# A change to a kernel

A Trainium2 kernel in raw Bass. Each change is traced through the code before it is run; then its result is given, and at the end why.

## The inputs

The reference program's inputs, by name, type and shape:

~~~text
L0_attn_hidden_states: float32 [1, 1024, 512]
L0_attn_wq: float32 [512, 512]
L0_attn_bq: float32 [512]
L0_attn_wk: float32 [512, 512]
L0_attn_bk: float32 [512]
L0_attn_wv: float32 [512, 512]
L0_attn_bv: float32 [512]
L0_attn_wl: float32 [512, 512]
L0_attn_bl: float32 [512]
L0_ffn_gate: float32 [8, 16]
L0_ffn_kernel: float32 [512, 512]
L0_ffn_bias: float32 [512]
L0_ffn_lora_A: float32 [16, 32, 512]
L0_ffn_lora_B: float32 [16, 512, 32]
L0_ffn_lora_A_shared: float32 [32, 512]
L0_ffn_lora_B_shared: float32 [512, 32]
L0_c: float32 [1, 512]
L0_wmod: float32 [512, 3072]
~~~

## The kernel

This version passes the check below. Parts that the changes do not touch are left out, as marked.

~~~python
from contextlib import ExitStack
import concourse.bass as bass
from concourse import mybir
F32 = mybir.dt.float32
F32R = mybir.dt.float32r
ALU = mybir.AluOpType
ACT = mybir.ActivationFunctionType
AX_X = mybir.AxisListType.X
AX_XY = mybir.AxisListType.XY
P = 128
BANKS = 8
BANK = 512
EPS = 1e-5
V_FIRST = 3
GATE_FLOOR = 0.25
def bank_plan(NB, IC, NHG, NS):
    last = NS - 1
    uses = [("h_t", i, "a") for i in range(IC)]
    uses += [("mod_attn", 0, "v")]
    uses += [("wq_t", i, "v") for i in range(IC)]
    uses += [("h_t", IC + i, "a") for i in range(IC)]
    uses += [("q", i, "a") for i in range(IC)]
    uses += [("wk_t", i, "v") for i in range(IC)]
    uses += [("q", IC + i, "a") for i in range(IC)]
    uses += [("wv_t", i, "v") for i in range(IC)]
    uses += [("k", i, "a") for i in range(2)]
    uses += [("mod_ffn", 0, "v"), ("gate_attn", 0, "v"), ("gate_ffn", 0, "v")]
    uses += [("k", i, "a") for i in range(2, 2 * IC)]
    uses += [("v", i, "a") for i in range(V_FIRST)]
    for s in range(NS):
        uses += [("scores", s, "a")]
        if s % 2 and s // 2 + V_FIRST < 2 * IC:
            uses += [("v", s // 2 + V_FIRST, "a")]
    uses += [("as_t", 0, "a"), ("bs_t", 0, "a")]
    uses += [("b_t", i, "a") for i in range(IC)]
    uses += [("a_eff", i, "a") for i in range(IC // 2)]
    uses += [("ctx", s, "v") for s in range(NS)]
    uses += [("ctx_t", i, "v") for i in range(NHG // 2)]
    uses += [("b_eff", 0, "a")]
    uses += [("ctx_t", i, "v") for i in range(NHG // 2, NHG)]
    uses += [("b_eff", 1, "a"), ("h2_t", 0, "a"), ("h2_t", 1, "a")]
    for j in range(NB):
        if 0 < j < NB - 1:
            uses += [("h2_t", j + 1, "a")]
        uses += [("ax", j, "v"), ("out", j, "v")]
    return uses
def adaln_block(nc, x, wq, bq, wk, bk, wv, bv, gate, kern, bias, lora_a, lora_b, lora_as, lora_bs, cond, wmod, out):
    tokens, hid = x.shape[1], x.shape[2]
    lora_n, rank = lora_a.shape[0], lora_a.shape[1]
    D = 16
    H = hid // D
    NB = tokens // P
    IC = hid // P
    HALF = 2
    SLOT = NB // HALF
    NHG = H // 4
    GB = BANK // (HALF * H)
    NS = P // GB
    NCH = NS // 2
    CH = 2 * BANK
    RCH = CH // H
    SCALE = float(D) ** -0.5
    W = IC * hid
    NBH = NB // 2
    KERN_AT = NS // 2 - 2
    assert NB == 8 and IC == 4 and H == 32 and gate.shape[0] == NB and lora_n * rank == hid and rank == 32
    NG = P // rank
    uses = bank_plan(NB, IC, NHG, NS)
    use_no = {(s, i): u for u, (s, i, _) in enumerate(uses)}
    with ExitStack() as ctx:
        def sb(name, cols, dt=F32):
            return ctx.enter_context(nc.sbuf_tensor(name, [P, cols], dt))
        def sem(name):
            return ctx.enter_context(nc.semaphore(name))
        KB = 1024
        area = -(-nc.sbuf_base // 32) * 32
        sb("area", 192 * KB // 4)
        def at(name, kb, cols, dt=F32):
            return nc.alloc_sbuf_tensor_at(name, [P, cols], dt, offset=area + kb * KB)[:]
        N = NB * hid
        x_r = at("x", 0, N)
        h_full = at("h_full", 16, N)
        wm_attn_r = at("wm_attn", 32, 2 * W)
        wq_nat_r = at("wq_nat", 48, W)
        diag = at("diag", 0, SLOT * H * P)
        h2_hi = at("h2_hi", 0, N, F32R)
        h2_lo = at("h2_lo", 16, N, F32R)
        b_hi_r = at("b_hi", 32, N, F32R)
        b_lo_r = at("b_lo", 48, N, F32R)
        q_r = at("q", 64, N)
        wk_nat_r = at("wk_nat", 80, W)
        wv_nat_r = at("wv_nat", 88, W)
        k2_r = at("k2", 64, HALF * H * P)
        p_t = at("p_t", 64, HALF * H * P)
        xn2_r = at("xn2", 64, N)
        h2_full = at("h2_full", 80, N)
        wm_rest_r = at("wm_rest", 96, 4 * W)
        k_r = at("k", 112, N)
        sreg = at("s", 96, HALF * H * P)
        b_cat_r = at("b_cat", 96, N)
        kern_nat = at("kern_nat", 112, W)
        b_raw_r = at("b_raw", 120, 2 * hid)
        wA_hi = at("wA_hi", 128, W, F32R)
        wA_lo = at("wA_lo", 136, W, F32R)
        b_t_r = at("b_t", 128, W)
        a_cat_r = at("a_cat", 136, IC * NB * 2 * rank)
        wk_hi = at("wk_hi", 144, W, F32R)
        wk_lo = at("wk_lo", 152, W, F32R)
        v_r = at("v", 144, N)
        xres = at("xres", 144, N)
        hT_hi = at("hT_hi", 160, N, F32R)
        hT_lo = at("hT_lo", 176, N, F32R)
        ctx_r = at("ctx_c", 160, N)
        la_nat_r = at("la_nat", 176, W)
        lb_nat_r = at("lb_nat", 184, W)
        kern_hi = at("kern_hi", 176, W, F32R)
        kern_lo = at("kern_lo", 184, W, F32R)
        gmix_r = sb("gmix", IC * NB // NG * P)
        b_col = sb("b_col", 3 * IC)
        ga_bc = sb("ga_bc", hid)
        gb_bc = sb("gb_bc", hid)
        bs_nat_r = sb("bs_nat", IC * rank)
        ident = sb("ident", P)
        ones = sb("ones", P)
        half_mask = sb("half_mask", HALF)
        d_mask = sb("d_mask", D)
        rank_mask = sb("rank_mask", rank)
        ga_col = sb("ga_col", H)
        gate_col = sb("gate_col", IC * NB)
        silu = sb("silu", 4 * IC)
        modc = sb("modc", 4 * IC)
        ax_parts = sb("ax_parts", 2 * P, F32R)
        bias_bc = sb("bias_bc", hid)
        stats = sb("stats", NB * 6)
        mv = sb("mv", NB * 2)
        std = sb("std", NB)
        rstd = sb("rstd", NB)
        rmax = sb("rmax", 2 * RCH)
        rsum = sb("rsum", 2 * RCH)
        rinv = sb("rinv", 2 * RCH)
        ps = ctx.enter_context(nc.psum_tensor("ps", [P, BANKS * BANK], F32))
        def chunked(reg):
            return reg.rearrange("p (c n) -> p c n", c=IC)
        x_v = xres.rearrange("p (j n) -> p j n", j=NB)
        x_hjd = xres.rearrange("p (j h d) -> p h j d", j=NB, d=D)
        xn_v = x_r.rearrange("p (j n) -> p j n", j=NB)
        xn2 = xn2_r.rearrange("p (j n) -> p j n", j=NB)
        wm_attn = chunked(wm_attn_r)
        wm_rest = chunked(wm_rest_r)
        wq_nat, wk_nat, wv_nat = chunked(wq_nat_r), chunked(wk_nat_r), chunked(wv_nat_r)
        sign_tmp = wm_rest[:, 1, 0:hid]
        q_c, k_c, v_c = (t.rearrange("p (c n) -> p c n", c=IC) for t in (q_r, k_r, v_r))
        k2_j = k2_r.rearrange("p (f n) -> p f n", f=HALF)
        diag_s = diag.rearrange("p (s n) -> p s n", s=SLOT)
        diag_g = diag.rearrange("p (m g) -> p m g", g=P)
        k2_g = k2_r.rearrange("p (n g) -> p n g", g=P)
        pT_g = p_t.rearrange("p (g n) -> p g n", g=P)
        s_rows = sreg.rearrange("p (c r t) -> p c r t", c=NCH, t=H)
        ctx_c = ctx_r.rearrange("p (h g) -> p h g", g=P)
        ctx_w = ctx_r.rearrange("p (h g) -> p g h", g=P)
        h2F = h2_full.rearrange("p (j c t) -> p j c t", j=NB, c=IC)
        gmix = gmix_r[:].rearrange("p (c n) -> p c n", c=IC)
        la_nat, lb_nat = chunked(la_nat_r), chunked(lb_nat_r)
        as_nat = ga_bc
        b_tail = ga_bc
        bs_nat = bs_nat_r[:].rearrange("p (c r) -> p c r", c=IC)
        b_t = chunked(b_t_r)
        a_cat = a_cat_r.rearrange("p (c b r) -> p c b r", c=IC, b=NB)
        b_cat, b_hi, b_lo = (t.rearrange("p (b o) -> p b o", b=NB)
                             for t in (b_cat_r, b_hi_r, b_lo_r))
        b_raw = b_raw_r.rearrange("p (q o) -> p q o", q=2)
        psum_written = sem("psum_written")
        dve_emptied = sem("dve_emptied")
# ... lines 174 to 192 left out
        k_half_in = sem("k_half_in")
        b_tail_in = sem("b_tail_in")
        b_eff_in = [sem(f"b_eff_in{b}") for b in range(NB)]
        out_sent = sem("out_sent")
# ... lines 197 to 205 left out
        kern_hi_made = sem("kern_hi_made")
# ... lines 207 to 231 left out
        kern_scaled = sem("kern_scaled")
        tail_scaled = sem("tail_scaled")
        b_scaled = sem("b_scaled")
        ones_made = sem("ones_made")
        def bank(stage, i):
            b = use_no[stage, i] % BANKS
            return ps[:, b * BANK:(b + 1) * BANK]
        def written(stage, i):
            return use_no[stage, i] + 1
        def emptied(stage, i):
            u = use_no[stage, i]
            who = uses[u][2]
            return (dve_emptied if who == "v" else act_emptied), sum(1 for w in uses[:u + 1] if w[2] == who)
        block = ctx.enter_context(nc.Block())
        @block.sync
        def _(sp):
# ... lines 248 to 253 left out
            for c in range(IC):
                sp.dma_start(wm_attn[:, c, :], wm[:, c, 0:2 * hid]).then_inc(wm_attn_in[c], 16)
            for c in range(IC):
                sp.dma_start(wq_nat[:, c, :],
# ... lines 258 to 268 left out
            sp.dma_start(b_col[:, 2 * IC:3 * IC], bv.rearrange("(p c) -> p c", c=IC),
                         allow_slow_non_contiguous=True).then_inc(b_col_in, 16)
            sp.dma_start(wm_rest, wm[:, :, 2 * hid:6 * hid]).then_inc(wm_rest_in, 16)
            sp.dma_start(wv_nat, wv.rearrange("(p c) n -> p c n", c=IC)).then_inc(wv_in, 16)
            sp.dma_start(bs_nat, lora_bs.rearrange("(c p) r -> p c r", p=P)).then_inc(lsh_in, 16)
# ... lines 274 to 279 left out
            for j in range(NB):
                if j % NBH == 0:
                    sp.wait_ge(*emptied("q", (j // NBH + 1) * IC - 1))
                sp.dma_start(diag_s[j * D:(j + 1) * D, j // HALF, :],
                             q_c[:, :, j * P:(j + 1) * P]).then_inc(q_diag_in, 16)
# ... lines 285 to 288 left out
            for j in range(NB):
                if j % NBH == 0:
                    sp.wait_ge(*emptied("k", (j // NBH + 1) * IC - 1))
                sp.dma_start(k2_j[j * D:(j + 1) * D, j % HALF, :],
                             k_c[:, :, j * P:(j + 1) * P]).then_inc(k_half_in, 16)
            sp.wait_ge(psum_written, written("v", 2 * IC - 1))
            for c in range(IC):
                sp.dma_start(lb_nat[:, c, :].rearrange("p (n r) -> p n r", r=rank),
                             lora_b[:, c * P:(c + 1) * P, :].rearrange("n p r -> p n r")).then_inc(lb_in, 16)
            sp.dma_start(la_nat, lora_a.rearrange("(c n) r i -> (n r) c i", n=NG)).then_inc(la_in, 16)
            sp.wait_ge(psum_written, written("scores", NS - 1))
            sp.wait_ge(*emptied("v", 2 * IC - 1))
            for s in range(SLOT):
                for f in range(HALF):
# ... lines 303 to 311 left out
            for r0 in (rank, 3 * rank):
                sp.dma_start(b_cat[r0:r0 + rank],
                             b_tail[shared, :].unsqueeze(1).to_broadcast([rank, NB, hid])).then_inc(b_tail_in, 16)
            for b in range(NB):
                q, r = b // NG, slice(rank * (b % NG), rank * (b % NG + 1))
                if b % NG == 0:
                    sp.wait_ge(b_scaled, q + 1)
                for r0 in (0, 2 * rank):
                    sp.dma_start(b_cat[r0:r0 + rank, b, :], b_raw[r, q, :]).then_inc(b_eff_in[b], 16)
            orow = out[0].rearrange("(j p) n -> p j n", p=P)
            for j in range(NB):
                sp.wait_ge(*emptied("out", j))
                sp.dma_start(orow[:, j, :], x_v[:, j, :]).then_inc(out_sent, 16)
            sp.wait_ge(out_sent, 16 * NB)
        @block.gpsimd
        def _(pool):
# ... lines 328 to 332 left out
            def take_lo(banks):
                for i in banks:
                    k = i // IC
                    c = slice((i % IC) * tokens + k * BANK, (i % IC) * tokens + (k + 1) * BANK)
                    pool.wait_ge(h_hi_made, i + 1)
                    nc.gpsimd.tensor_tensor(hT_lo[:, c], h_full[:, i * BANK:(i + 1) * BANK], hT_hi[:, c].bitcast(F32),
                                            ALU.subtract).then_inc(h_split, 1)
            def clear(s):
                nc.gpsimd.memset(diag_s[:, s, :], 0.0).then_inc(diag_zero, 1)
# ... lines 342 to 352 left out
            pool.wait_ge(masks_made, 1)
            nc.gpsimd.tensor_tensor(gmix.rearrange("p c (b r) -> p (c b) r", r=rank),
                                    gate_col[:].unsqueeze(2).to_broadcast([P, IC * NB, rank]),
                                    rank_mask[:].unsqueeze(1).to_broadcast([P, IC * NB, rank]),
# ... lines 357 to 369 left out
            nc.gpsimd.tensor_tensor(bias_bc[:], bias_bc[:], gb_bc[:], ALU.mult).then_inc(bias_scaled, 1)
            pool.wait_ge(*emptied("bs_t", 0))
            pool.wait_ge(normed, NCH)
            pool.wait_ge(bias_scaled, 1)
# ... lines 374 to 377 left out
            while s < NS:
                if s == KERN_AT:
                    pool.wait_ge(kern_in, 16)
                    nc.gpsimd.tensor_tensor(chunked(kern_nat), chunked(kern_nat),
                                            gb_bc[:].unsqueeze(1).to_broadcast([P, IC, hid]),
                                            ALU.mult).then_inc(kern_scaled, 1)
                n = 2 if s < NS - 2 else 1
                pool.wait_ge(*emptied("ctx", s + n - 1))
                part = ctx_c[:, :, s * GB:(s + n) * GB]
                nc.gpsimd.tensor_tensor(part, part, ga_col[:].unsqueeze(2).to_broadcast([P, H, n * GB]),
                                        ALU.mult).then_inc(ctx_gated, 1)
                s += n
            def scale_b(i):
                pool.wait_ge(*emptied("b_eff", i))
                nc.gpsimd.tensor_tensor(b_raw[:, i, :], b_raw[:, i, :], gb_bc[:], ALU.mult).then_inc(b_scaled, 1)
            scale_b(0)
            for j in range(NB):
# ... lines 395 to 402 left out
        def _(act):
            def empty(stage, i, dst, src=None):
                act.wait_ge(psum_written, written(stage, i))
                nc.scalar.activation(dst, bank(stage, i) if src is None else src, ACT.Copy).then_inc(act_emptied, 1)
            act.wait_ge(cond_in, 16)
            nc.scalar.activation(silu[:, IC:2 * IC], silu[:, 0:IC], ACT.Exp, scale=-1.0).then_inc(exp_c, 1)
            def take_hi(stage, i, hi):
                act.wait_ge(psum_written, written(stage, i))
                nc.scalar.activation(hi[:, i * BANK:(i + 1) * BANK], bank(stage, i), ACT.Copy).then_inc(w_hi_made, 1)
            def deviations(k, j0, j1):
                act.wait_ge(var_ready, k + 1)
                nc.scalar.activation(std[:, j0:j1], mv[:].rearrange("p (j s) -> p j s", s=2)[:, j0:j1, 1],
                                     ACT.Sqrt).then_inc(std_ready, 1)
            def h_t(i):
                act.wait_ge(psum_written, written("h_t", i))
                nc.scalar.activation(h_full[:, i * BANK:(i + 1) * BANK], bank("h_t", i), ACT.Identity,
                                     bias=modc[:, i % IC:i % IC + 1],
                                     scale=modc[:, IC + i % IC:IC + i % IC + 1]).then_inc(act_emptied, 1)
            def project(stage, i, dst, n):
                act.wait_ge(psum_written, written(stage, i))
                c = i % IC
                nc.scalar.activation(dst[:, c, (i // IC) * BANK:(i // IC + 1) * BANK], bank(stage, i), ACT.Identity,
                                     bias=b_col[:, n * IC + c:n * IC + c + 1]).then_inc(act_emptied, 1)
            deviations(0, 0, NBH)
            act.wait_ge(*emptied("mod_attn", 0))
            for i in range(IC):
                h_t(i)
                take_hi("wq_t", i, wA_hi)
            deviations(1, NBH, NB)
            for i in range(IC, 2 * IC):
                h_t(i)
            act.wait_ge(b_col_in, 16 * (2 * IC + 1))
            for i in range(IC):
                project("q", i, q_c, 0)
            for i in range(IC):
                take_hi("wk_t", i, wk_hi)
            for i in range(IC, 2 * IC):
                project("q", i, q_c, 0)
            for i in range(IC):
                take_hi("wv_t", i, wA_hi)
            act.wait_ge(mod_summed, 2)
            for i in range(2 * IC):
                project("k", i, k_c, 1)
            for i in range(V_FIRST):
                project("v", i, v_c, 2)
            def exp_chunk(c):
                act.wait_ge(shifted, c + 1)
                nc.scalar.activation(s_rows[:, c], s_rows[:, c], ACT.Exp, scale=SCALE).then_inc(exped, 1)
            act.wait_ge(k_half_in, 16 * NB)
            act.wait_ge(gates_ready, 1)
            for c in range(NCH):
                for s in (2 * c, 2 * c + 1):
                    empty("scores", s, sreg[:, s * BANK:(s + 1) * BANK])
                if c + V_FIRST < 2 * IC:
                    project("v", c + V_FIRST, v_c, 2)
                if c:
                    exp_chunk(c - 1)
            exp_chunk(NCH - 1)
            act.wait_ge(psum_written, written("as_t", 0))
            nc.scalar.activation(a_cat[:, :, :, rank:2 * rank],
                                 bank("as_t", 0)[:, 0:IC * rank].rearrange("p (c r) -> p c r", c=IC)
                                 .unsqueeze(2).to_broadcast([P, IC, NB, rank]), ACT.Copy).then_inc(act_emptied, 1)
            empty("bs_t", 0, b_tail[rank:2 * rank, :], bank("bs_t", 0)[0:rank, :])
            for i in range(IC):
                empty("b_t", i, b_t[:, i, :])
            for i in range(IC // 2):
                empty("a_eff", i, a_cat[:, 2 * i:2 * i + 2, :, 0:rank],
                      bank("a_eff", i).rearrange("p (c b r) -> p c b r", c=2, b=NB))
            act.wait_ge(v_diag_in, 16 * NB)
            for s in range(NS):
                act.wait_ge(psum_written, written("ctx", s))
                nc.scalar.activation(ctx_w[:, s * GB:(s + 1) * GB, :],
                                     bank("ctx", s).rearrange("p (g f h) -> p g f h", f=HALF, h=H)[:, :, 0, :],
                                     ACT.Copy, scale=half_mask[:, 0:1]).then_inc(ctx_low, 1)
                if s == KERN_AT + 4:
                    act.wait_ge(kern_scaled, 1)
                    nc.scalar.activation(kern_hi, kern_nat, ACT.Copy).then_inc(kern_hi_made, 1)
            empty("b_eff", 0, b_raw[:, 0, :])
            empty("b_eff", 1, b_raw[:, 1, :])
            def b_high_part(j):
                act.wait_ge(b_eff_in[j], 16 * 2)
                nc.scalar.activation(b_hi[:, j, :], b_cat[:, j, :], ACT.Copy).then_inc(b_hi_made, 1)
            def h2_t(j):
                act.wait_ge(psum_written, written("h2_t", j))
                for c in range(IC):
                    ins = nc.scalar.activation(h2F[:, j, c, :], bank("h2_t", j)[:, c * P:(c + 1) * P], ACT.Identity,
                                               bias=modc[:, 2 * IC + c:2 * IC + c + 1],
                                               scale=modc[:, 3 * IC + c:3 * IC + c + 1])
                    if j == 0 and c < IC - 1:
                        ins.then_inc(h2_begun, 1)
                ins.then_inc(act_emptied, 1)
            def h2_high_part(j):
                act.wait_ge(*emptied("h2_t", j))
                nc.scalar.activation(h2_hi[:, j * hid:(j + 1) * hid], h2_full[:, j * hid:(j + 1) * hid],
                                     ACT.Copy).then_inc(h2_hi_made, 1)
            deviations(2, 0, 2)
            act.wait_ge(*emptied("mod_ffn", 0))
            act.wait_ge(b_tail_in, 16 * 2)
            b_high_part(0)
            h2_t(0)
            h2_high_part(0)
            deviations(3, 2, 4)
            h2_t(1)
            for j in range(NB):
                if 0 < j < NB - 1:
                    h2_t(j + 1)
                if j >= 2:
                    act.wait_ge(psum_written, written("out", j - 2))
                act.wait_ge(psum_written, written("ax", j))
                nc.scalar.activation(ax_parts[0:2 * rank, j % 2 * P:(j % 2 + 1) * P],
                                     bank("ax", j)[0:2 * rank, 0:P], ACT.Copy).then_inc(ax_hi_made, 1)
                if j + 1 < NB:
                    h2_high_part(j + 1)
                    b_high_part(j + 1)
                if j % 2 == 0 and j + 4 < NB:
                    deviations(4 + j // 2, j + 4, j + 6)
        @block.vector
        def _(dve):
            chain = [0]
            def link(ins):
                chain[0] += 1
                ins.then_inc(dve_chain, 1)
                dve.wait_ge(dve_chain, chain[0])
            mv_v = mv[:].rearrange("p (j s) -> p j s", s=2)
            dve.wait_ge(exp_c, 1)
            link(nc.vector.tensor_scalar(silu[:, 2 * IC:3 * IC], silu[:, IC:2 * IC], 1.0, None, ALU.add))
            link(nc.vector.reciprocal(silu[:, 3 * IC:4 * IC], silu[:, 2 * IC:3 * IC]))
            nc.vector.tensor_tensor(silu[:, 2 * IC:3 * IC], silu[:, 0:IC], silu[:, 3 * IC:4 * IC],
                                    ALU.mult).then_inc(silu_ready, 1)
            def layer_norm_stats(j0, j1, x_v, arrived=None):
                for j in range(j0, j1):
                    if arrived:
                        dve.wait_ge(arrived[j], 16)
                    ins = nc.vector.bn_stats(stats[:, 6 * j:6 * j + 6], x_v[:, j, :])
                link(ins)
                for j in range(j0, j1):
                    ins = nc.vector.bn_aggr(mv_v[:, j, :], stats[:, 6 * j:6 * j + 6])
                link(ins)
                nc.vector.tensor_scalar(mv_v[:, j0:j1, 1], mv_v[:, j0:j1, 1], EPS, None, ALU.add).then_inc(var_ready, 1)
            def normalise(k, j0, j1, dst, x_v):
                dve.wait_ge(std_ready, k + 1)
                link(nc.vector.reciprocal(rstd[:, j0:j1], std[:, j0:j1]))
                for j in range(j0, j1):
                    nc.vector.tensor_scalar(dst[:, j, :], x_v[:, j, :], mv_v[:, j, 0:1], rstd[:, j:j + 1],
                                            ALU.subtract, ALU.mult).then_inc(xn_ready, 1)
            def modulation(w, arrived):
                dve.wait_ge(silu_ready, 1)
                dve.wait_ge(arrived[0], 16)
                link(nc.vector.tensor_scalar(w[:, 0], w[:, 0], silu[:, 2 * IC:2 * IC + 1], None, ALU.mult))
                for c in range(1, IC):
                    dve.wait_ge(arrived[c], 16)
                    ins = nc.vector.scalar_tensor_tensor(out=w[:, 0], in0=w[:, c],
                                                         scalar=silu[:, 2 * IC + c:2 * IC + c + 1], in1=w[:, 0],
                                                         op0=ALU.mult, op1=ALU.add)
                    if c + 1 < IC:
                        link(ins)
                ins.then_inc(mod_summed, 1)
            def mod_columns(stage, o0):
                dve.wait_ge(psum_written, written(stage, 0))
                nc.vector.tensor_copy(modc[:, o0:o0 + IC], bank(stage, 0)[:, 0:IC])
                nc.vector.tensor_scalar(modc[:, o0 + IC:o0 + 2 * IC], bank(stage, 0)[:, IC:2 * IC], 1.0, None,
                                        ALU.add).then_inc(dve_emptied, 1)
            weights_taken = [0]
            def take_lo(stage, i, hi, lo):
                weights_taken[0] += 1
                dve.wait_ge(w_hi_made, weights_taken[0])
                c = slice(i * BANK, (i + 1) * BANK)
                nc.vector.tensor_tensor(lo[:, c], bank(stage, i), hi[:, c].bitcast(F32),
                                        ALU.subtract).then_inc(dve_emptied, 1)
            def take_h_hi(i):
                c = slice((i % IC) * tokens + i // IC * BANK, (i % IC) * tokens + (i // IC + 1) * BANK)
                dve.wait_ge(*emptied("h_t", i))
                nc.vector.tensor_copy(hT_hi[:, c], h_full[:, i * BANK:(i + 1) * BANK]).then_inc(h_hi_made, 1)
            layer_norm_stats(0, NBH, xn_v, x_in)
# ... lines 577 to 603 left out
            for name, dst in (("gate_attn", ga_bc), ("gate_ffn", gb_bc)):
                dve.wait_ge(psum_written, written(name, 0))
                link(nc.vector.tensor_scalar(sign_tmp, bank(name, 0), 0.0, 2.0, ALU.is_ge, ALU.mult))
                nc.vector.scalar_tensor_tensor(out=dst[:], in0=sign_tmp, scalar=-1.0, in1=bank(name, 0),
                                               op0=ALU.add, op1=ALU.mult).then_inc(dve_emptied, 1)
                dve.wait_ge(*emptied(name, 0))
                link(nc.vector.tensor_scalar(dst[:], dst[:], GATE_FLOOR, None, ALU.max))
                ins = nc.vector.scalar_tensor_tensor(out=dst[:], in0=sign_tmp, scalar=-1.0, in1=dst[:],
# ... lines 612 to 623 left out
            def row_max(c):
                b = c % 2
                dve.wait_ge(*emptied("scores", 2 * c + 1))
                m = rmax[:, b * RCH:(b + 1) * RCH]
                link(nc.vector.tensor_reduce(m, s_rows[:, c], AX_X, ALU.max))
                nc.vector.tensor_tensor(s_rows[:, c], s_rows[:, c], m.unsqueeze(2).to_broadcast([P, RCH, H]),
                                        ALU.subtract).then_inc(shifted, 1)
            def row_sum(c):
                b = c % 2
                dve.wait_ge(exped, c + 1)
                link(nc.vector.tensor_reduce(rsum[:, b * RCH:(b + 1) * RCH], s_rows[:, c], AX_X, ALU.add))
                if c >= 2:
                    dve.wait_ge(normed, c - 1)
                nc.vector.reciprocal(rinv[:, b * RCH:(b + 1) * RCH], rsum[:, b * RCH:(b + 1) * RCH]).then_inc(inv_ready, 1)
# ... lines 638 to 641 left out
            def turn(c):
                dve.wait_ge(normed, c + 1)
                nc.vector.transpose(p_t[:, c * CH:(c + 1) * CH], sreg[:, c * CH:(c + 1) * CH]).then_inc(turned, 1)
# ... lines 645 to 649 left out
            for s in range(NS):
                dve.wait_ge(ctx_low, s + 1)
                dst = ctx_w[:, s * GB:(s + 1) * GB, :]
                nc.vector.scalar_tensor_tensor(
                    out=dst, in0=bank("ctx", s).rearrange("p (g f h) -> p g f h", f=HALF, h=H)[:, :, 1, :],
                    scalar=half_mask[:, 1:2], in1=dst, op0=ALU.mult, op1=ALU.add).then_inc(dve_emptied, 1)
                if s == KERN_AT + 4:
                    dve.wait_ge(kern_hi_made, 1)
                    nc.vector.tensor_tensor(kern_lo, kern_nat, kern_hi.bitcast(F32),
                                            ALU.subtract).then_inc(kern_split, 1)
            dve.wait_ge(x_again, 16)
            for i in range(NHG):
                dve.wait_ge(psum_written, written("ctx_t", i))
                dst = x_hjd[:, 4 * i:4 * i + 4]
                nc.vector.tensor_tensor(dst, bank("ctx_t", i).rearrange("p (h j d) -> p h j d", h=4, d=D), dst,
                                        ALU.add).then_inc(dve_emptied, 1)
            dve.wait_ge(*emptied("ctx_t", NHG - 1))
            def split_h2(j):
                c = slice(j * hid, (j + 1) * hid)
                dve.wait_ge(h2_hi_made, j + 1)
                nc.vector.tensor_tensor(h2_lo[:, c], h2_full[:, c], h2_hi[:, c].bitcast(F32),
                                        ALU.subtract).then_inc(h2_split, 1)
# ... lines 672 to 676 left out
            for j in range(NB):
                dve.wait_ge(ax_hi_made, j + 1)
                c = slice(j % 2 * P, (j % 2 + 1) * P)
                nc.vector.tensor_tensor(ax_parts[2 * rank:4 * rank, c], bank("ax", j)[0:2 * rank, 0:P],
                                        ax_parts[0:2 * rank, c].bitcast(F32), ALU.subtract).then_inc(dve_emptied, 1)
                if j < NB - 1:
# ... lines 683 to 688 left out
                dve.wait_ge(biased, j + 1)
                nc.vector.tensor_tensor(x_v[:, j, :], bank("out", j), x_v[:, j, :], ALU.add).then_inc(dve_emptied, 1)
        @block.tensor
        def _(pe):
            def take(stage, i):
                u = use_no[stage, i]
                if u >= BANKS:
                    pe.wait_ge(*emptied(*uses[u - BANKS][0:2]))
                return bank(stage, i)
            def mod_columns(stage, w, cols):
                dst = take(stage, 0)
                for n, o0 in enumerate(cols):
                    ins = nc.tensor.matmul(dst[:, n:n + 1], w[:, 0, o0:o0 + P], ones[:, 0:1], start=True, stop=True)
                ins.then_inc(psum_written, 1)
            def gate_rows(stage, o0):
                nc.tensor.matmul(take(stage, 0), ones[:], wm_rest[:, 0, o0:o0 + hid],
                                 start=True, stop=True).then_inc(psum_written, 1)
            def transposes(stage, i, blocks):
                dst = take(stage, i)
                for n, src in enumerate(blocks):
                    k, m = src.shape[0], src.shape[1]
                    ins = nc.tensor.transpose(dst[0:m, n * k:(n + 1) * k], src, ident[0:k, 0:k])
                ins.then_inc(psum_written, 1)
            def weight_t(stage, w_nat, chunks):
                for i in chunks:
                    transposes(stage, i, [w_nat[:, c, i * P:(i + 1) * P] for c in range(IC)])
            def split_product(dst, a_hi, a_lo, b_hi, b_lo, start, stop):
                nc.tensor.matmul(dst, a_hi, b_lo, start=start, stop=False)
                nc.tensor.matmul(dst, a_lo, b_hi, start=False, stop=False)
                return nc.tensor.matmul(dst, a_hi, b_hi, start=False, stop=stop)
            def project_part(dst, k, o, c, w_hi, w_lo):
                t = slice(c * tokens + k * BANK, c * tokens + (k + 1) * BANK)
                w = slice(c * hid + o * P, c * hid + (o + 1) * P)
                return split_product(dst, w_hi[:, w], w_lo[:, w], hT_hi[:, t], hT_lo[:, t], c == 0, c == IC - 1)
            def project(stage, i, w_hi, w_lo):
                dst = take(stage, i)
                for c in range(IC):
                    ins = project_part(dst, i // IC, i % IC, c, w_hi, w_lo)
                ins.then_inc(psum_written, 1)
            def h_t(k):
                pe.wait_ge(xn_ready, (k + 1) * NBH)
                for i in range(IC):
                    transposes("h_t", k * IC + i,
                               [xn_v[:, j, i * P:(i + 1) * P] for j in range(k * NBH, (k + 1) * NBH)])
# ... lines 733 to 739 left out
            for c in range(IC):
                pe.wait_ge(h_split, c + 1)
                pe.wait_ge(*emptied("wq_t", c))
                for o in range(IC):
                    ins = project_part(take("q", o) if c == 0 else bank("q", o), 0, o, c, wA_hi, wA_lo)
                    if c == IC - 1:
                        ins.then_inc(psum_written, 1)
                if c == IC - 2:
                    h_t(1)
            pe.wait_ge(wk_in, 16 * IC)
            weight_t("wk_t", wk_nat, range(IC))
            pe.wait_ge(h_split, IC + 2)
            pe.wait_ge(h_split_end, 2)
            for i in range(IC, 2 * IC):
                project("q", i, wA_hi, wA_lo)
            pe.wait_ge(wv_in, 16)
            weight_t("wv_t", wv_nat, range(IC))
            pe.wait_ge(*emptied("wk_t", IC - 1))
            for i in range(2):
                project("k", i, wk_hi, wk_lo)
            pe.wait_ge(mod_summed, 2)
            mod_columns("mod_ffn", wm_rest, [hid + c * P for c in range(2 * IC)])
            gate_rows("gate_attn", 0)
            gate_rows("gate_ffn", 3 * hid)
            for i in range(2, 2 * IC):
                project("k", i, wk_hi, wk_lo)
            pe.wait_ge(*emptied("wv_t", IC - 1))
            for i in range(V_FIRST):
                project("v", i, wA_hi, wA_lo)
            pe.wait_ge(q_diag_in, 16 * NB)
            pe.wait_ge(k_half_in, 16 * NB)
            for s in range(NS):
                dst = take("scores", s)
                for n in range(GB):
                    g = s * GB + n
                    ins = nc.tensor.matmul(dst[:, n * HALF * H:(n + 1) * HALF * H], diag_g[:, :, g], k2_g[:, :, g],
                                           start=True, stop=True)
                ins.then_inc(psum_written, 1)
                if s % 2 and s // 2 + V_FIRST < 2 * IC:
                    project("v", s // 2 + V_FIRST, wA_hi, wA_lo)
            pe.wait_ge(lsh_in, 32)
            transposes("as_t", 0, [as_nat[0:rank, c * P:(c + 1) * P] for c in range(IC)])
            transposes("bs_t", 0, [bs_nat[:, c, :] for c in range(IC)])
            pe.wait_ge(lb_in, 16 * IC)
            weight_t("b_t", lb_nat, range(IC))
            pe.wait_ge(la_in, 16)
            pe.wait_ge(gmix_made, 1)
            for i in range(IC // 2):
                dst = take("a_eff", i)
                for n in range(2):
                    ic = 2 * i + n
                    for c in range(IC):
                        ins = nc.tensor.matmul(dst[:, n * NB * rank:(n + 1) * NB * rank],
                                               la_nat[:, c, ic * P:(ic + 1) * P], gmix[:, c, :],
                                               start=(c == 0), stop=(c == IC - 1))
                ins.then_inc(psum_written, 1)
            def b_eff(i, chunks):
                for c in chunks:
                    dst = take("b_eff", i) if c == 0 else bank("b_eff", i)
                    ins = nc.tensor.matmul(dst, gmix[:, c, i * P:(i + 1) * P], b_t[:, c, :],
                                           start=(c == 0), stop=(c == IC - 1))
                    if c == IC - 1:
                        ins.then_inc(psum_written, 1)
            pe.wait_ge(v_diag_in, 16 * NB)
            for s in range(NS):
                if s % 2 == 0:
                    pe.wait_ge(turned, s // 2 + 1)
                dst = take("ctx", s)
                for n in range(GB):
                    g = s * GB + n
                    ins = nc.tensor.matmul(dst[:, n * HALF * H:(n + 1) * HALF * H], diag_g[:, :, g], pT_g[:, g, :],
                                           start=True, stop=True)
                ins.then_inc(psum_written, 1)
            pe.wait_ge(*emptied("b_t", IC - 1))
            b_eff(0, range(IC // 2))
            pe.wait_ge(ctx_gated, NS // 2 + 1)
            for i in range(NHG):
                if i == NHG // 2:
                    b_eff(0, range(IC // 2, IC))
                transposes("ctx_t", i, [ctx_c[:, h, :] for h in range(4 * i, 4 * i + 4)])
            def h2_t(j):
                pe.wait_ge(xn_ready, NB + j + 1)
                transposes("h2_t", j, [xn2[:, j, c * P:(c + 1) * P] for c in range(IC)])
            b_eff(1, range(IC))
            h2_t(0)
            h2_t(1)
            for j in range(NB):
                if 0 < j < NB - 1:
                    h2_t(j + 1)
                if j == 0:
                    pe.wait_ge(*emptied("a_eff", IC // 2 - 1))
                dst = take("ax", j)[0:2 * rank, 0:P]
                for c in range(IC):
                    if j == 0 and c < IC - 1:
                        pe.wait_ge(h2_begun, c + 1)
                    elif c == IC - 1 or c == 0:
                        pe.wait_ge(*emptied("h2_t", j))
                    ins = nc.tensor.matmul(dst, a_cat[:, c, j, :], h2F[:, j, c, :], start=(c == 0), stop=(c == IC - 1))
                ins.then_inc(psum_written, 1)
                if j == 0:
                    pe.wait_ge(kern_split, 1)
                pe.wait_ge(h2_split, j + 1)
                dst = take("out", j)
                for c in range(IC):
                    t, o = slice(j * hid + c * P, j * hid + (c + 1) * P), slice(c * hid, (c + 1) * hid)
                    split_product(dst, h2_hi[:, t], h2_lo[:, t], kern_hi[:, o], kern_lo[:, o], c == 0, False)
                pe.wait_ge(b_split, j + 1)
                pe.wait_ge(*emptied("ax", j))
                t = slice(j % 2 * P, (j % 2 + 1) * P)
                nc.tensor.matmul(dst, ax_parts[:, t], b_hi[:, j, :], start=False, stop=False)
                nc.tensor.matmul(dst, ax_parts[0:2 * rank, t], b_lo[0:2 * rank, j, :],
                                 start=False, stop=True).then_inc(psum_written, 1)
_INS = ["L0_attn_hidden_states", "L0_attn_wq", "L0_attn_bq", "L0_attn_wk", "L0_attn_bk", "L0_attn_wv", "L0_attn_bv",
        "L0_ffn_gate", "L0_ffn_kernel", "L0_ffn_bias", "L0_ffn_lora_A", "L0_ffn_lora_B", "L0_ffn_lora_A_shared",
        "L0_ffn_lora_B_shared", "L0_c", "L0_wmod"]
_OUTS = [((1, 1024, 512), "float32")]
def kernel(**inputs):
    import numpy as _np
    import concourse.bacc as _bacc
    from concourse import mybir as _mybir
    from concourse.bass_utils import run_bass_kernel_spmd as _run
    nc = _bacc.Bacc("TRN2", target_bir_lowering=False, num_devices=1)
    arrays, args = {}, []
    for name in _INS:
        a = _np.ascontiguousarray(inputs[name])
        arrays[f"in_{name}_dram"] = a
        args.append(nc.dram_tensor(f"in_{name}_dram", a.shape, _mybir.dt.from_np(a.dtype), kind="ExternalInput").ap())
    for i, (shape, dtype) in enumerate(_OUTS):
        dt = _mybir.dt.from_np(_np.dtype(dtype))
        args.append(nc.dram_tensor(f"out_{i}_dram", shape, dt, kind="ExternalOutput").ap())
    adaln_block(nc, *args)
    r = _run(nc, [arrays], core_ids=[0])
    return r.results[0]["out_0_dram"]
~~~

## The check

Each version is built for the chip and then run in the instruction-level simulator with its race detector on. The run must end, and the outputs must be finite and agree with the reference within bounds. A version can fail by a data race, a semaphore race, a deadlock, NaN or inf, wrong values, a read of memory that it has not written, or a refusal by the build. The simulator fills memory that was never written with NaN and refuses most reads of bytes that still belong to an earlier tile. The race detector takes semaphore waits and drains, with what follows from them, as order. Queue order serves between TensorE's matmuls and transposes, except in the row-tile case below; on another engine it does not order a compute instruction's write after an earlier compute instruction's read, whatever the distance. It also counts as data races, when nothing orders them, two engines on one PSUM bank and 32-partition quadrant, reads included; two matmuls from different row tiles of one tiling mode into one bank and quadrant; and two Pool instructions in which different Q7 cores both read or both write the same 16 partitions, the cores being counted from each operand's start partition. A wait on an engine's compute instruction covers its earlier compute instructions. Most reads of SBUF or PSUM bytes last written under another tensor's name are refused, padding included.

## Change 1, to the kernel above

~~~diff
--- before.py
+++ after.py
@@ -33,16 +33,18 @@
             uses += [("v", s // 2 + V_FIRST, "a")]
     uses += [("as_t", 0, "a"), ("bs_t", 0, "a")]
     uses += [("b_t", i, "a") for i in range(IC)]
-    uses += [("a_eff", i, "a") for i in range(IC // 2)]
+    uses += [("a_eff", i, "a") for i in range(IC - 1)]
     uses += [("ctx", s, "v") for s in range(NS)]
-    uses += [("ctx_t", i, "v") for i in range(NHG // 2)]
-    uses += [("b_eff", 0, "a")]
-    uses += [("ctx_t", i, "v") for i in range(NHG // 2, NHG)]
-    uses += [("b_eff", 1, "a"), ("h2_t", 0, "a"), ("h2_t", 1, "a")]
+    uses += [("a_eff", IC - 1, "a")]
+    uses += [("ctx_t", i, "v") for i in range(NHG)]
+    uses += [("b_eff", 0, "a"), ("h2_t", 0, "a"), ("h2_t", 1, "a")]
     for j in range(NB):
         if 0 < j < NB - 1:
             uses += [("h2_t", j + 1, "a")]
-        uses += [("ax", j, "v"), ("out", j, "v")]
+        uses += [("ax", j, "v")]
+        if j == 0:
+            uses += [("b_eff", 1, "a")]
+        uses += [("out", j, "v")]
     return uses
 def adaln_block(nc, x, wq, bq, wk, bk, wv, bv, gate, kern, bias, lora_a, lora_b, lora_as, lora_bs, cond, wmod, out):
     tokens, hid = x.shape[1], x.shape[2]
@@ -465,9 +467,11 @@
             empty("bs_t", 0, b_tail[rank:2 * rank, :], bank("bs_t", 0)[0:rank, :])
             for i in range(IC):
                 empty("b_t", i, b_t[:, i, :])
-            for i in range(IC // 2):
-                empty("a_eff", i, a_cat[:, 2 * i:2 * i + 2, :, 0:rank],
-                      bank("a_eff", i).rearrange("p (c b r) -> p c b r", c=2, b=NB))
+            def take_a_eff(i):
+                empty("a_eff", i, a_cat[:, i, :, 0:rank],
+                      bank("a_eff", i)[:, 0:NB * rank].rearrange("p (b r) -> p b r", b=NB))
+            for i in range(IC - 1):
+                take_a_eff(i)
             act.wait_ge(v_diag_in, 16 * NB)
             for s in range(NS):
                 act.wait_ge(psum_written, written("ctx", s))
@@ -477,8 +481,8 @@
                 if s == KERN_AT + 4:
                     act.wait_ge(kern_scaled, 1)
                     nc.scalar.activation(kern_hi, kern_nat, ACT.Copy).then_inc(kern_hi_made, 1)
+            take_a_eff(IC - 1)
             empty("b_eff", 0, b_raw[:, 0, :])
-            empty("b_eff", 1, b_raw[:, 1, :])
             def b_high_part(j):
                 act.wait_ge(b_eff_in[j], 16 * 2)
                 nc.scalar.activation(b_hi[:, j, :], b_cat[:, j, :], ACT.Copy).then_inc(b_hi_made, 1)
@@ -497,10 +501,9 @@
                                      ACT.Copy).then_inc(h2_hi_made, 1)
             deviations(2, 0, 2)
             act.wait_ge(*emptied("mod_ffn", 0))
-            act.wait_ge(b_tail_in, 16 * 2)
-            b_high_part(0)
             h2_t(0)
             h2_high_part(0)
+            act.wait_ge(b_tail_in, 16 * 2)
             deviations(3, 2, 4)
             h2_t(1)
             for j in range(NB):
@@ -511,6 +514,9 @@
                 act.wait_ge(psum_written, written("ax", j))
                 nc.scalar.activation(ax_parts[0:2 * rank, j % 2 * P:(j % 2 + 1) * P],
                                      bank("ax", j)[0:2 * rank, 0:P], ACT.Copy).then_inc(ax_hi_made, 1)
+                if j == 0:
+                    b_high_part(0)
+                    empty("b_eff", 1, b_raw[:, 1, :])
                 if j + 1 < NB:
                     h2_high_part(j + 1)
                     b_high_part(j + 1)
@@ -784,15 +790,14 @@
             weight_t("b_t", lb_nat, range(IC))
             pe.wait_ge(la_in, 16)
             pe.wait_ge(gmix_made, 1)
-            for i in range(IC // 2):
+            def a_eff(i):
                 dst = take("a_eff", i)
-                for n in range(2):
-                    ic = 2 * i + n
-                    for c in range(IC):
-                        ins = nc.tensor.matmul(dst[:, n * NB * rank:(n + 1) * NB * rank],
-                                               la_nat[:, c, ic * P:(ic + 1) * P], gmix[:, c, :],
-                                               start=(c == 0), stop=(c == IC - 1))
+                for c in range(IC):
+                    ins = nc.tensor.matmul(dst[:, 0:NB * rank], la_nat[:, c, i * P:(i + 1) * P], gmix[:, c, :],
+                                           start=(c == 0), stop=(c == IC - 1))
                 ins.then_inc(psum_written, 1)
+            for i in range(IC - 1):
+                a_eff(i)
             def b_eff(i, chunks):
                 for c in chunks:
                     dst = take("b_eff", i) if c == 0 else bank("b_eff", i)
@@ -810,24 +815,24 @@
                     ins = nc.tensor.matmul(dst[:, n * HALF * H:(n + 1) * HALF * H], diag_g[:, :, g], pT_g[:, g, :],
                                            start=True, stop=True)
                 ins.then_inc(psum_written, 1)
-            pe.wait_ge(*emptied("b_t", IC - 1))
-            b_eff(0, range(IC // 2))
+            a_eff(IC - 1)
             pe.wait_ge(ctx_gated, NS // 2 + 1)
             for i in range(NHG):
-                if i == NHG // 2:
-                    b_eff(0, range(IC // 2, IC))
                 transposes("ctx_t", i, [ctx_c[:, h, :] for h in range(4 * i, 4 * i + 4)])
             def h2_t(j):
                 pe.wait_ge(xn_ready, NB + j + 1)
                 transposes("h2_t", j, [xn2[:, j, c * P:(c + 1) * P] for c in range(IC)])
-            b_eff(1, range(IC))
+            pe.wait_ge(*emptied("b_t", IC - 1))
+            b_eff(0, range(IC))
+            b_eff(1, [0, 1])
             h2_t(0)
             h2_t(1)
+            b_eff(1, [2])
             for j in range(NB):
                 if 0 < j < NB - 1:
                     h2_t(j + 1)
                 if j == 0:
-                    pe.wait_ge(*emptied("a_eff", IC // 2 - 1))
+                    pe.wait_ge(*emptied("a_eff", IC - 1))
                 dst = take("ax", j)[0:2 * rank, 0:P]
                 for c in range(IC):
                     if j == 0 and c < IC - 1:
@@ -837,6 +842,7 @@
                     ins = nc.tensor.matmul(dst, a_cat[:, c, j, :], h2F[:, j, c, :], start=(c == 0), stop=(c == IC - 1))
                 ins.then_inc(psum_written, 1)
                 if j == 0:
+                    b_eff(1, [3])
                     pe.wait_ge(kern_split, 1)
                 pe.wait_ge(h2_split, j + 1)
                 dst = take("out", j)
~~~

### Trace

1. Hunks in order.
 - `bank_plan`: `a_eff` becomes four uses (three before `ctx`, one after); `b_eff` 0 moves behind all `ctx_t`; `b_eff` 1 goes between `ax` 0 and `out` 0.
 - ACT, a_eff: `take_a_eff(i)` empties 256 columns into `a_cat[:, i, :, 0:rank]`; three calls come before the ctx loop.
 - ACT, after ctx: `take_a_eff(3)` is added and `empty("b_eff", 1, ...)` is removed.
 - ACT, start of the tail: `b_high_part(0)` leaves; the `b_tail_in` wait moves behind `h2_high_part(0)`.
 - ACT loop, j = 0: `b_high_part(0)` and the emptying of `b_eff` 1 follow the `ax` copy.
 - PE, a_eff: one chunk per bank, 0 to 2 early.
 - PE, after ctx: `a_eff(3)`; `b_eff(0)` whole after ctx_t; `b_eff(1)` in parts [0, 1], [2]; the `a_eff` wait names index 3.
 - PE loop, j = 0: `b_eff(1, [3])` after `ax` 0.

2. Use numbers. GB = 512/64 = 8, NS = 16, NHG = 8. Earlier stages give `scores`/`v` 43–63, `as_t` 64, `bs_t` 65, `b_t` 66–69. Now `a_eff` 0–2 are 70–72, `ctx` 73–88, `a_eff` 3 is 89, `ctx_t` 90–97, `b_eff` 0 is 98, `h2_t` 0 and 1 are 99 and 100, `ax` 0 is 101, `b_eff` 1 is 102, `out` 0 is 103, `h2_t` 2 is 104, `ax` 1 is 105, `out` 1 is 106.

3. Does PE raise `psum_written` in that order? It goes a_eff 0–2, ctx, a_eff 3, ctx_t, b_eff 0 (inc at c = 3), the b_eff 1 parts [0, 1] without an inc, h2_t 0, h2_t 1, part [2], ax 0, part [3] with the inc, out 0. This is the plan's order, so every `written(...)` value is right.

4. Do the ACT counts match? The "a" uses run a_eff 0–2, a_eff 3, b_eff 0, h2_t 0, h2_t 1, b_eff 1, h2_t 2. The ACT program has `take_a_eff(IC - 1)`, `empty("b_eff", 0, ...)`, `h2_t(0)`, `h2_t(1)`, then at j = 0 `empty("b_eff", 1, ...)`, and `h2_t(2)` at j = 1. They agree. The DVE order of ctx, ctx_t, ax, out is unchanged.

5. Bank reuse. `a_eff` 0 (70, bank 6) waits for use 62, `scores` 14. `ctx` 7 (80) waits for `a_eff` 2 (72). `a_eff` 3 (89, bank 1) waits for use 81, `ctx` 8, emptied by DVE. `b_eff` 1 (102, bank 6) waits for use 94, `ctx_t` 4. While that group stays open, PE writes banks 3, 4 and 5 (99–101), so no `start=True` clears bank 6. By the Trainium skill's PSUM page `first_mm` clears only the bank holding its output, which keeps the group's partial sum.

6. Could the split `b_eff` 1 cause a cycle? ACT at j = 0 waits for `ax` 0, then for `b_eff_in[0]`, which needs `b_scaled` 1 from `scale_b(0)`, which needs `b_eff` 0 emptied: earlier on ACT. `b_eff` 1 needs only PE progress past `ax` 0. SP takes b = 0 to 3 on the first scaling and waits for the second only at b = 4. The place of `scale_b(1)` is in omitted lines 395–402, so that part remains unverified.

7. What does the moved `a_eff(3)` read? `la_nat[:, c, 3 * P:4 * P]` for c = 0 to 3, and `gmix`. `gmix_r` has its own `sb` allocation. `la_nat_r = at("la_nat", 176, W)` covers W = 4 * 512 = 2048 words, 8 KB: 176 to 184 KB of the area. Another name lies there: `kern_hi = at("kern_hi", 176, W, F32R)`, exactly the same bytes.

8. When is `kern_hi` written? ACT executes `nc.scalar.activation(kern_hi, kern_nat, ACT.Copy)` when `s == KERN_AT + 4`. KERN_AT = 16 // 2 - 2 = 6, so s = 10: behind waits for `written("ctx", 10)` = 84 and for `kern_scaled`. Before the change all a_eff matmuls preceded ctx 0, so the wait for ctx 10 covered their reads of `la_nat`. Now `a_eff(3)` comes after ctx 15 and completes as count 90.

9. Is the ACT write ordered after that read? ACT's strongest PE wait before it is 84; counts 85 to 90 come later. `kern_scaled` comes from Pool, after `emptied("ctx", ...)` waits for the parts below ctx 6 or so, and `kern_in`. A DMA filling `kern_nat` has no printed tie to `a_eff(3)`. In fact a tie there would block: ACT cannot pass s = 10 without `kern_hi`, while PE's ctx 15 needs only `ctx` 7 emptied. No printed line makes the write wait for count 90.

10. Is the opposite order established, the write before the read? PE's waits up to `a_eff(3)` are `turned` up to 8, `emptied` ctx 7 for ctx 15, and `emptied` ctx 8 for bank 1. DVE empties ctx 8 after `ctx_low` 9, which ACT raises at s = 8, two passes before `kern_hi`. The DVE wait on `kern_hi_made` is also at s = 10. So PE can issue `a_eff(3)` without any knowledge of the ACT write. The two are unordered in both directions.

11. Which symptom comes first? PE becomes ready at about DVE's s = 8; ACT reaches the `kern_hi` copy after s = 10 and after Pool has scaled 2048 columns. The Trainium skill's ScalarE page gives about 0.83 ns per element, so that copy alone takes nearly 2 µs, and the read may fall before or during it. If the read came after the write, the bytes would belong to `kern_hi` and be refused; an early read still leaves an unordered write-after-read, which the detector reports whatever the timing.

12. Remaining places. `b_t` (128–136 KB) has no later overlay among the printed names, so the late `b_eff` still finds it. `a_cat` chunk 3 is written before `ax` by `emptied("a_eff", 3)`, which PE awaits. The moved `b_tail_in` wait still precedes `b_high_part(0)`. The new `a_eff` output is 256 fp32 columns, inside one bank.

13. Forecast: counts, banks and ACT order hold. The fault is `a_eff(3)` reading `la_nat` at 176 KB while ACT writes `kern_hi` at 176 KB, with no semaphore between them. A data race is expected first; a refused read of another tensor's bytes is the less likely face of the same fault.

Verdict before the run: it fails with a data race (chance of passing: 4 in 100).

### Result

The version failed with a data race.

~~~text
RaceCondition: Single-core race (core 0)
READ(la_nat_82) without proper synchronization with prior op WRITE(kern_hi_84) which is Activation instruction #92, but this READ is only synchronized with Activation instructions through #89.
Prior Instruction I-527 : ACT Activation wait:S[kern_scaled]>=1 out=[dt.float32r@kern_hi_84_set:[[2048, 128], [1, 2048]]] in=[dt.float32@kern_nat_69_set:[[2048, 128], [1, 2048]], 0, 1, 0] func=ActivationFunctionType.Copy  update:S[kern_hi_made]++1
Current Instruction I-1841 :  PE Matmult wait:S[dve_emptied]>=25 out=[dt.float32@ps_set+512:[[4096, 128], [1, 256]]] in=[dt.float32@gmix_set:[[1024, 128], [1, 256]], dt.float32@la_nat_82_set+384:[[2048, 128], [1, 128]]] start_tensor_calc=True stop_tensor_calc=False tile_size=(128, 128) tile_position=(0, 0) 
~~~

## Trying a fix

Steps 7 to 10 found this fault: I-1841 is `a_eff(3)` (`la_nat` at +384), I-527 the ACT copy into `kern_hi` at the same 176 KB. This repair puts that copy behind the read; `take_a_eff(IC - 1)` already waits for it. DVE's `kern_lo` step moves along, to s = 15.

~~~diff
--- before.py
+++ after.py
@@ -479,8 +479,7 @@
                                      bank("ctx", s).rearrange("p (g f h) -> p g f h", f=HALF, h=H)[:, :, 0, :],
                                      ACT.Copy, scale=half_mask[:, 0:1]).then_inc(ctx_low, 1)
-                if s == KERN_AT + 4:
-                    act.wait_ge(kern_scaled, 1)
-                    nc.scalar.activation(kern_hi, kern_nat, ACT.Copy).then_inc(kern_hi_made, 1)
             take_a_eff(IC - 1)
+            act.wait_ge(kern_scaled, 1)
+            nc.scalar.activation(kern_hi, kern_nat, ACT.Copy).then_inc(kern_hi_made, 1)
             empty("b_eff", 0, b_raw[:, 0, :])
             def b_high_part(j):
@@ -660,5 +659,5 @@
                     out=dst, in0=bank("ctx", s).rearrange("p (g f h) -> p g f h", f=HALF, h=H)[:, :, 1, :],
                     scalar=half_mask[:, 1:2], in1=dst, op0=ALU.mult, op1=ALU.add).then_inc(dve_emptied, 1)
-                if s == KERN_AT + 4:
+                if s == NS - 1:
                     dve.wait_ge(kern_hi_made, 1)
                     nc.vector.tensor_tensor(kern_lo, kern_nat, kern_hi.bitcast(F32),
~~~

ACT now writes `kern_hi` after its wait for count 90, which covers every read of `la_nat`. No cycle appears: `a_eff(3)` needs only `ctx` 8 emptied, and DVE empties `ctx` 15 before it waits for `kern_hi_made`. No counted semaphore changes its order. The remaining risk is a second fault behind the first, above all the place of `scale_b(1)` in left-out lines against the late `b_eff` 1. Chance of passing: 80 in 100.

The patched version passed the check.

The pass confirms that both accesses are now ordered and that the late `b_eff` 1 brings no deadlock; the patched version was not run on a chip. The patch cures the fault and keeps the change's order on PE. It gives up the kernel split inside the ctx passes. By the printed waits, a wait for `written("a_eff", IC - 1)` before the copy at s = 10 would also put the copy behind the read, and would keep the split inside the ctx passes; no run tested it. No run tested the DVE hunk alone.

## Why change 1 failed

The rule comes from the check's text: a read and another engine's write of the same bytes need an order made by semaphore waits or drains, or by what follows from them, whatever the timing.

In the kernel before the change every `a_eff` matmul preceded ctx 0 on PE, so ACT's wait for ctx 10, which is count 83 under that plan, covered them.

A chip would be exposed too: the Trainium skill's architecture page calls unsynchronised access by parallel engines a real hazard, and `a_eff(3)` could multiply kernel bits.

The trace in hindsight. Steps 7 to 10 decided it: the shared bytes, the missing wait for count 90, and ACT known to PE only through s = 8.

Step 9 is false in "a tie there would block": PE's path to `a_eff(3)` needs the ctx passes of ACT only through s = 8 (`ctx` 8 emptied), so ACT could wait for count 90 at s = 10 without a cycle.

Step 11 is false in "If the read came after the write, the bytes would belong to `kern_hi` and be refused": the message lists the write as prior, and a race was reported.

Step 6 left `scale_b(1)` open on left-out lines. The failing run does not settle it, but the patched version leaves the place of `scale_b(1)` unchanged and passes.

To carry over. When a matmul is moved later on PE, look up every other tensor name laid over its operands' bytes, and check that each writer meant to come later still waits, directly or through another engine, for the moved instruction at its new place.
